# A change to a kernel

A Trainium2 kernel in raw Bass. Each change is traced through the code before it is run; then its result is given, and at the end why.

## The inputs

From the reference program:

~~~python
kernel_name = 'mk_early_fusion_d1_tok_img512_r4_da41ed'
~~~

The reference program's inputs, by name, type and shape:

~~~text
x: float32 [128, 3, 176, 208]
txt: float32 [128, 32, 128]
L0_tok_W: float32 [128, 768]
L0_tok_b: float32 [128]
L0_tok_cls_token: float32 [1, 1, 128]
L0_tok_pos_emb: float32 [1, 144, 1]
L0_attn_We1: float32 [128, 256]
L0_attn_be1: float32 [256]
L0_attn_We2: float32 [256, 128]
L0_attn_be2: float32 [128]
L0_attn_Wk1: float32 [128, 256]
L0_attn_bk1: float32 [256]
L0_attn_Wk2: float32 [256, 128]
L0_attn_bk2: float32 [128]
L0_ffn_Wr: float32 [128, 8]
L0_ffn_W1: float32 [8, 128, 512]
L0_ffn_b1: float32 [8, 512]
L0_ffn_W2: float32 [8, 512, 128]
L0_ffn_b2: float32 [8, 128]
~~~

## The kernel

This version passes the check below. Parts that the changes do not touch are left out, as marked.

~~~python
import concourse.bass as bass
from concourse import mybir
from contextlib import ExitStack
import numpy as np
IMGS = 128
PATCHES = 143
TXT = 32
TOK = 1 + PATCHES + TXT
HALF = TOK // 2
D = 128
PK = 6
PAIRS = IMGS // 2
SIDE = 112
REST = TOK - SIDE
STARTS = (0, TOK + REST, SIDE)
WIDE = STARTS[1] + 128
HTW = 416
XD = D + 8
JUNK = -1e30
HID = 256
DA = 64
E = 8
F = 512
FT = F // 128
CAP = 1024
CH = CAP // 128
COLS = 2 * IMGS
BLK = COLS // 128
EPS = 1e-5
GRP = 128 // E
FOLDS = 4
GN = HALF * COLS // GRP
LATE = 8
EARLY = PAIRS - LATE
PARTS = (2 * SIDE * EARLY // GRP, 2 * REST * EARLY // GRP, 2 * SIDE * LATE // GRP, 2 * REST * LATE // GRP)
HI_BITS = 14
LO_BITS = 16
HI_STEPS = HI_BITS // 2
STEPS = (HI_BITS + LO_BITS) // 2
LOOK = 5
HE = E // 2
RING = 3
TW = HALF + 2
def fusion_program(nc, x, txt, tok_w, tok_b, cls, pos, w_up, b_up, w_e2, w_e2t, b_e2, b_e2t, w_kq, b_kq,
# ... lines 45 to 47 left out
    ALU = mybir.AluOpType
    ACT = mybir.ActivationFunctionType
    AX = mybir.AxisListType
    out_pairs = out.rearrange("(t m) n d -> t m n d", m=2)
    rows_dram = out.rearrange("i n d -> (i n) d")
    xm_dram = nc.dram_tensor("xm_dram", (IMGS * TOK, D), mybir.dt.float32, kind="Internal").ap()
    xm_pairs = xm_dram.rearrange("(t m n) d -> t m n d", m=2, n=TOK)
    ab_dram = [nc.dram_tensor(name, (E, SIDE, 2, n), mybir.dt.float32, kind="Internal").ap()
               for name, n in (("ab_early", EARLY), ("ab_late", LATE))]
    rest_dram = [nc.dram_tensor(name, (E, 2 * REST, n), mybir.dt.float32, kind="Internal").ap()
                 for name, n in (("rest_early", EARLY), ("rest_late", LATE))]
    ctx = ExitStack()
    with ctx:
        def sb(name, shape, dt=f32):
            return ctx.enter_context(nc.sbuf_tensor(name, shape, dt))
        def sem(name):
            return ctx.enter_context(nc.semaphore(name))
        ident_s = sb("ident_s", [128, 128])
# ... lines 66 to 84 left out
        bup_s = sb("bup_s", [128, 4])
        we2_s = sb("we2_s", [128, 2, XD])
        be2_s = sb("be2_s", [128, XD])
        we2t_s = sb("we2t_s", [D, 2, 128])
        be2t_s = sb("be2t_s", [D, 128])
        turn_w = sb("turn_w", [128, XD])
        wkq_s = sb("wkq_s", [128, 2, 128])
        bkq_s = sb("bkq_s", [128, 1])
        wr_s = sb("wr_s", [D, E])
        sizes = (PK * D, PK * D, PK * 2 * PATCHES, PK * 2 * PATCHES, 4 * TOK, 4 * TOK)
# ... lines 95 to 102 left out
        w1_s = sb("w1_s", [D, E, F])
        b1_s = sb("b1_s", [128, E, FT])
        w2_s = sb("w2_s", [128, E, FT, D])
        b2_s = sb("b2_s", [128, E, D])
        xs = sb("xs", [128, 2, PK, 2 * PATCHES])
        xs_hi, xs_lo = [p.rearrange("p (k n) -> p k n", k=PK) for p in part[2:4]]
        shared = sb("shared", [128, 2 * FT * 512])
        hid = shared[:, 0:4 * WIDE].rearrange("p (m n) -> p m n", m=4)
        hT = shared[:, 4 * WIDE:4 * WIDE + 2 * HTW].rearrange("p (k n) -> p k n", k=2)
        at = 4 * WIDE + 2 * HTW
        h0 = shared[:, at:at + 6 * XD].rearrange("p (k c d) -> p k c d", k=2, c=3)
        at += 6 * XD
        prob = shared[:, at:at + 3 * TOK].rearrange("p (c k) -> p c k", c=3)
        st1 = sb("st1", [128, 3, 6])
        mv1 = sb("mv1", [128, 3, 2])
        rs1 = sb("rs1", [128, 2, 3])
        xn = sb("xn", [128, 3, D])
        xnT_hi = sb("xnT_hi", [D, 2 * TOK], f32r)
        xnT_lo = sb("xnT_lo", [D, 2 * TOK], f32r)
        hid_hi, hid_lo = [p.rearrange("p (m n) -> p m n", m=2) for p in part[4:6]]
        kT = sb("kT", [DA, 2 * TOK])
        qT = sb("qT", [DA, WIDE])
        emb = sb("emb", [128, 3, XD])
        nmax = sb("nmax", [128, 3])
        rsum = sb("rsum", [128, 3])
        rinv = sb("rinv", [128, 3])
        side_T = sb("side_T", [SIDE, 3, 128])
        rest_T = sb("rest_T", [128, 3, 128])
        h1 = sb("h1", [128, 2, 3, XD])
        st2 = sb("st2", [128, 3, 6])
        mv2 = sb("mv2", [128, 3, 2])
        rs2 = sb("rs2", [128, 2, 3])
        shift = sb("shift", [128, 2, 3])
        minus_s = sb("minus_s", [128, 3])
# ... lines 137 to 179 left out
        first = sb("first", [128, BLK, E])
# ... lines 181 to 187 left out
        CT = CH * 128
# ... lines 189 to 196 left out
        B = [ctx.enter_context(nc.psum_tensor(f"bank{n}", [128, 512], f32)) for n in range(8)]
# ... lines 198 to 223 left out
        s_kq = sem("kq_done")
        s_k = sem("kT_ready")
        s_q = sem("qT_ready")
        s_em = sem("emb_done")
        s_emb = sem("emb_ready")
        s_sc = sem("scores_done")
# ... lines 230 to 308 left out
        NW = 14
        NL = 10
        def slot16(t, par):
            return 8 * (t - par) + 16
        def slot96(t, par):
            return 48 * (t - par) + 96
        def wait(eng, s, value):
            if not isinstance(value, int) or value > 0:
                eng.wait_ge(s, value)
        def steps(eng, step):
            for t in range(-3, 2):
                step(t, t % 2)
            with eng.Fori(2, PAIRS - 7, 2) as i:
                step(i, 0)
                step(i + 1, 1)
            for t in range(PAIRS - 6, PAIRS + 1):
                step(t, t % 2)
        def there(t):
            return not isinstance(t, int) or 0 <= t < PAIRS
        def product(pe, to, w_hi, w_lo, x_hi, x_lo, start, stop):
            pe.matmul(to, w_lo, x_hi, start=start, stop=False)
            pe.matmul(to, w_hi, x_hi, start=False, stop=False)
            return pe.matmul(to, w_hi, x_lo, start=False, stop=stop)
        def looked_up(e):
            return B[6:8] if e < LOOK else B[0:2]
        def table_bank(k):
            return B[5 - k % 2][:, 0:2 * BLK * (HALF + 1)].rearrange("p (e b n) -> p e b n", e=2, b=BLK)
        def chunk(rows, c):
            return rows[:, STARTS[c]:STARTS[c] + 128]
        UP = [B[2], B[3], B[4], B[6]]
        REST_AT = (0, 2, 1)
        block = ctx.enter_context(nc.Block())
        @block.sync
        def _(sp):
            def load_x(t, par):
                wait(sp, s_xl, 2 * t - 2)
                sp.dma_start(xs[:, par], x[t]).then_inc(s_x[par], 16)
            def load_txt(t, par):
                wait(sp, s_t0, t - 1)
                sp.dma_start(hT[:, par, 1 + PATCHES:1 + PATCHES + 2 * TXT], txt[t]).then_inc(s_txt[par], 16)
            def store_rows(to, rows, done):
                for m, at, n, c, token in ((0, 0, SIDE, 0, 0), (1, 0, SIDE - 1, 1, 1), (1, SIDE - 1, 1, 1, 0),
                                           (0, 0, REST, 2, SIDE), (1, REST, TXT, 2, 1 + PATCHES),
                                           (1, REST + TXT, REST - TXT, 2, SIDE)):
                    sp.dma_start(to[m, token:token + n], rows[at:at + n, c, 0:D]).then_inc(done, 16)
            def store(t, par):
                wait(sp, s_h1, t + 1)
                store_rows(out_pairs[t], h1[:, par], s_out[par])
            def store_xm(t, par):
                wait(sp, s_xm, t + 1)
                store_rows(xm_pairs[t], xm[:, par], s_xs[par])
# ... lines 360 to 363 left out
            for dst, src in ((tokb_s[:], tok_b), (cls_s[:], cls), (wr_s[:], wr), (turn_w[:, 0:D], ident),
                             (pos_s[:], pos), (ident_s[:], ident), (wup_s[:], w_up), (bup_s[:], b_up),
                             (we2_s[:, :, 0:D], w_e2), (we2t_s[:], w_e2t), (be2_s[:, 0:D], b_e2),
                             (be2t_s[:], b_e2t), (wkq_s[:], w_kq), (bkq_s[:], b_kq)):
# ... lines 368 to 372 left out
            def to_scratch(part, pairs):
                for m in range(2):
                    sp.dma_start(ab_dram[part][:, :, m].rearrange("e p t -> p e t"), lg[0:SIDE, :, m, pairs]
                                 ).then_inc(b_ls, 16)
                sp.dma_start(rest_dram[part].rearrange("e p t -> p e t"), lg[:, :, 2, pairs]
                             ).then_inc(b_ls, 16)
            def by_group(part):
                sp.wait_ge(b_ls, 48 * (part + 1))
                a, b, c = sum(PARTS[0:2 * part]), sum(PARTS[0:2 * part + 1]), sum(PARTS[0:2 * part + 2])
                sp.dma_start(lgs[:, a:b], ab_dram[part].rearrange("e p c t -> e (p c t)").rearrange(
                    "e (k n) -> (e k) n", k=GRP)).then_inc(b_ll, 16)
                sp.dma_start(lgs[:, b:c], rest_dram[part].rearrange("e p t -> e (p t)").rearrange(
                    "e (k n) -> (e k) n", k=GRP)).then_inc(b_ll, 16)
            def by_row(part, first, n):
                ab, rest = ab_dram[part], rest_dram[part]
                low = SIDE - HALF
                for k, m, to, rows in ((0, 0, 0, ab[:, 0:HALF, 0]), (0, 1, 0, ab[:, SIDE - 1:SIDE, 1]),
                                       (0, 1, 1, ab[:, 0:HALF - 1, 1]), (1, 0, 0, ab[:, HALF:SIDE, 0]),
                                       (1, 1, 0, ab[:, HALF - 1:SIDE - 1, 1]), (1, 0, low, rest[:, 0:REST]),
                                       (1, 1, low, rest[:, REST + TXT:2 * REST]),
                                       (1, 1, HALF - TXT, rest[:, REST:REST + TXT])):
                    at = (2 * k + m) * PAIRS + first
                    sp.dma_start(lg_rows[to:to + rows.shape[1], :, at:at + n], rows.rearrange("e p t -> p e t")
                                 ).then_inc(b_lr, 16)
            def step(t, par):
                if there(t + 5):
                    load_x(t + 5, 1 - par)
                if there(t + 4):
                    load_txt(t + 4, par)
                if there(t - 1):
                    store_xm(t - 1, 1 - par)
                if there(t):
                    store(t, par)
                if isinstance(t, int) and t == PAIRS - 4:
                    sp.wait_ge(s_lg, EARLY)
                    to_scratch(0, slice(0, EARLY))
                if isinstance(t, int) and t == PAIRS - 3:
                    by_group(0)
# ... lines 411 to 417 left out
        def _(pe):
            pe.wait_ge(s_wl, 1)
            def project(t, par, half):
                pe.wait_ge(s_xl, 2 * t + 1 + half)
                if half == 0:
                    wait(pe, s_h0, t - 1)
                for k in range(3 * half, 3 * half + 3):
                    last = product(pe, B[par][:, 0:2 * PATCHES], tokw_hi[:, k, :], tokw_lo[:, k, :],
                                   xs_hi[:, k, :], xs_lo[:, k, :], k == 0, k == PK - 1)
                last.then_inc(s_pj[half], 1)
            def centre_router():
                pe.wait_ge(s_w, 16 * NW)
                pe.wait_ge(s_const, 1)
                pe.matmul(B[5][:, 0:E], ones_s[:], wr_s[:], start=True, stop=True).then_inc(s_cs, 1)
                pe.wait_ge(s_wc, 1)
                for m in range(2):
                    pe.matmul(B[7][:, m * E:(m + 1) * E], we2t_s[:, m, :], turn_w[:, D:XD], start=True, stop=True)
                pe.matmul(B[7][:, 2 * E:3 * E], be2t_s[:], turn_w[:, D:XD], start=True, stop=True
                          ).then_inc(s_ew, 1)
            def turn_h(t, par):
                pe.wait_ge(s_hT, t + 1)
                if isinstance(t, int) and t == 0:
                    centre_router()
                    pe.wait_ge(s_wl, 2)
                    pe.wait_ge(s_ht0, 1)
                for c in range(3):
                    last = pe.matmul(B[par][:, c * XD:(c + 1) * XD], chunk(hT[:, par], c), turn_w[:],
                                     start=True, stop=True)
                last.then_inc(s_t0, 1)
            def turn_xn(t):
                pe.wait_ge(s_xn, t + 1)
                for c, rows in ((0, SIDE), (1, SIDE), (2, 128)):
                    last = pe.transpose(B[6][:, STARTS[c]:STARTS[c] + rows], xn[0:rows, c, :],
                                        ident_s[0:rows, 0:rows])
                last.then_inc(s_t1, 1)
            def up(t):
                pe.wait_ge(s_xnl, t + 1)
                for m in range(4):
                    product(pe, UP[m][:, 0:2 * TOK], wup_hi[:, m, :], wup_lo[:, m, :], xnT_hi[:],
                            xnT_lo[:], True, True).then_inc(s_up, 1)
            def keys(t):
                for m in range(2):
                    pe.wait_ge(s_rl[m], t + 1)
                    last = product(pe, B[2][:, 0:2 * TOK], wkq_hi[:, m, :], wkq_lo[:, m, :],
                                   hid_hi[:, m, :], hid_lo[:, m, :], m == 0, m == 1)
                last.then_inc(s_kq, 1)
            def embed(t):
                pe.wait_ge(s_ra, 4 * t + 4)
                wait(pe, s_h1, t)
                if isinstance(t, int) and t == 0:
                    pe.wait_ge(s_ex, 1)
                for c in range(3):
                    for m in range(2):
                        last = pe.matmul(B[7][:, c * XD:(c + 1) * XD],
                                         chunk(hid[:, 2 + m, :], c),
                                         we2_s[:, m, :], start=(m == 0), stop=(m == 1))
                last.then_inc(s_em, 1)
            def scores(t):
                pe.wait_ge(s_k, t + 1)
                pe.wait_ge(s_q, t + 1)
                for m in range(2):
                    last = pe.matmul(B[4][:, m * TOK:(m + 1) * TOK], chunk(qT, m),
                                     kT[:, m * TOK:(m + 1) * TOK], start=True, stop=True)
                last.then_inc(s_sc, 1)
                for m, at, key, n in ((0, 0, 0, TOK), (1, 0, STARTS[1], SIDE), (1, SIDE, TOK, REST)):
                    first = SIDE + m * REST
                    last = pe.matmul(B[5][m * REST:(m + 1) * REST, at:at + n], qT[:, first:first + REST],
                                     kT[:, key:key + n], start=True, stop=True)
                last.then_inc(s_sc, 1)
            def turn_prob(t):
                flat = prob[:].rearrange("p c k -> p (c k)")
                for c in range(3):
                    pe.wait_ge(s_exp, 3 * t + 1 + c)
                    at = c * TOK + (REST if c == 1 else 0)
                    pe.transpose(B[2][0:SIDE, c * 128:(c + 1) * 128], flat[:, at:at + SIDE], ident_s[:])
                    if c == 1:
                        pe.transpose(B[3][:, REST:REST + 128], flat[:, SIDE:SIDE + 2 * REST], ident_s[:])
                for m, to in ((0, 128 + REST), (1, 0)):
                    last = pe.matmul(B[3][m * REST:(m + 1) * REST, to:to + REST], prob[:, 2, SIDE:TOK],
                                     ident_s[:, m * REST:(m + 1) * REST], start=True, stop=True)
                last.then_inc(s_ta, 1)
            def attend(t):
                pe.wait_ge(s_emb, t + 1)
                pe.wait_ge(s_pa, t + 1)
                pe.wait_ge(s_pd, t + 1)
                for m in range(2):
                    to = B[7][:, m * XD:(m + 1) * XD]
                    pe.matmul(to, side_T[:, m, :], emb[0:SIDE, m, :], start=True, stop=False)
                    pe.matmul(to, rest_T[:, REST_AT[m], :], emb[:, 2, :], start=False, stop=True)
                for m in range(2):
                    pe.matmul(B[7][m * REST:(m + 1) * REST, 2 * XD:3 * XD], side_T[:, 2, m * REST:(m + 1) * REST],
                              emb[0:SIDE, m, :], start=True, stop=False)
                pe.matmul(B[7][:, 2 * XD:3 * XD], rest_T[:, REST_AT[2], :], emb[:, 2, :], start=False,
                          stop=True).then_inc(s_o, 1)
            def step(t, par):
                if there(t):
                    keys(t)
                    embed(t)
                    scores(t)
                if there(t + 3):
                    project(t + 3, 1 - par, 0)
                if there(t + 2):
                    turn_h(t + 2, par)
                if there(t):
                    turn_prob(t)
                if there(t + 1):
                    turn_xn(t + 1)
                if there(t):
                    attend(t)
                if there(t + 1):
                    up(t + 1)
                if there(t + 3):
                    project(t + 3, 1 - par, 1)
            steps(pe, step)
            pe.wait_ge(s_const, 2)
            def turn_spread(n):
                pe.wait_ge(b_sp, n)
                pe.transpose(B[n % 2][:, 0:128], spread[:], ident_s[:]).then_inc(b_sT, 1)
            turn_spread(1)
            turn_spread(2)
            pe.matmul(B[3][:, 2:3], group_s[:], rows_s[:], start=True, stop=False)
            with pe.Fori(1, STEPS + 1) as i:
                pe.wait_ge(b_mk, i)
# ... lines 541 to 556 left out
            def prefixes(g):
                if g:
                    pe.wait_ge(b_ch, 2)
                for w, ready in enumerate((b_eq, b_gt)):
                    for e in range(g * HE, (g + 1) * HE):
                        pe.wait_ge(ready, e + 1)
                        for b in range(BLK):
                            at = (e % 2 * BLK + b) * HALF
                            last = pe.matmul(B[2 * w + e % HE // 2][:, at:at + HALF],
                                             gteq[:, w, e, b * 128:(b + 1) * 128], upto_b[:], start=True, stop=True)
                        if e % 2:
                            last.then_inc(b_px, 1)
            def ranks_before_columns(g):
                pe.wait_ge(b_to, 4 * g + 4)
                if g:
                    pe.wait_ge(b_ta, 2)
                to = B[4][:, 0:4 * HE].rearrange("p (w e b) -> p w e b", w=2, e=HE)
                pe.matmul(to[:, :, :, 0], before_b[:], totals[:, g, :, :, 0], start=True, stop=True)
                pe.matmul(to[:, :, :, 1], before_b[:], totals[:, g, :, :, 1], start=True, stop=False)
                pe.matmul(to[:, :, :, 1], ones_b[:], totals[:, g, :, :, 0], start=False, stop=True)
                for b in range(BLK):
                    last = pe.matmul(B[4][:, 4 * HE:5 * HE], ones_b[:], totals[:, g, 1, :, b],
                                     start=(b == 0), stop=(b == BLK - 1))
                last.then_inc(b_pf, 1)
            def prefix_changes(k):
                pe.wait_ge(b_ch, k + 1)
                if k >= 2:
                    pe.wait_ge(b_ta, k - 1)
                of, to = chosen[:, k % 2], table_bank(k)
                pe.matmul(to[:, :, 0, 0:HALF], change_b, of[:, :, 0, :], start=True, stop=True)
                pe.matmul(to[:, :, 1, 0:HALF], change_b, of[:, :, 1, :], start=True, stop=False)
                pe.matmul(to[:, :, 1, 0:HALF], wrap_b, of[:, :, 0, :], start=False, stop=True)
                pe.matmul(to[:, :, 0, HALF], last_b, of[:, :, 0, HALF - 1], start=True, stop=True)
                pe.matmul(to[:, :, 1, HALF], last_b, of[:, :, 1, HALF - 1], start=True, stop=False)
                pe.matmul(to[:, :, 1, HALF], first_b, of[:, :, 0, HALF - 1], start=False, stop=True
                          ).then_inc(b_df, 1)
# ... lines 593 to 631 left out
            def val_logits(e):
                pe.wait_ge(c_gT, 2 * e + 2)
                for c in range(CH):
                    last = pe.matmul(B[0][:, c:c + 1], gT[:, e % 2, c, :], wr_s[:, e:e + 1],
                                     start=True, stop=True)
                last.then_inc(c_v, 1)
            def expert_up(n):
                e, q = n // 2, n % 2
                pe.wait_ge(c_gp, e + 1)
                for f in range(FT):
                    k = n * FT + f
                    cols = slice(f * 128, (f + 1) * 128)
                    if k >= 4:
                        pe.wait_ge(c_ge, k - 3)
                    product(pe, B[2 + k % 4][:, :], w1_hi[:, e % 2, cols], w1_lo[:, e % 2, cols],
                            gT_hi[:, e % 2, 4 * q:4 * q + 4, :], gT_lo[:, e % 2, 4 * q:4 * q + 4, :],
                            True, True).then_inc(c_up, 1)
# ... lines 649 to 677 left out
        def _(act):
            def round_x(t, par, half):
                act.wait_ge(s_x[par], slot16(t, par))
                wait(act, s_pj[half], t)
                part = slice(3 * half, 3 * half + 3)
                act.copy(xs_hi[:, part, :], xs[:, par, part, :]).then_inc(s_xh, 1)
            def keep_hT(t, par):
                act.wait_ge(s_pj[1], t + 1)
                act.wait_ge(s_txt[par], slot16(t, par))
                wait(act, s_t0, t - 1)
                to = hT[:, par, 1:1 + 2 * (TOK + TXT - 1)].rearrange("p (m n) -> p m n", m=2)
                act.activation(to[:, :, 0:PATCHES],
                               B[par][:, 0:2 * PATCHES].rearrange("p (m n) -> p m n", m=2),
                               ACT.Identity, bias=tokb_s[:]).then_inc(s_hT, 1)
            def relus(t):
                for m in range(4):
                    act.wait_ge(s_up, 4 * t + 1 + m)
                    wait(act, s_rl[m] if m < 2 else s_em, t)
                    act.activation(hid[:, m, 0:2 * TOK], UP[m][:, 0:2 * TOK], ACT.Relu,
                                   bias=bup_s[:, m:m + 1]).then_inc(s_ra, 1)
                    if m < 2:
                        act.wait_ge(s_ra, 4 * t + 1 + m)
                        wait(act, s_kq, t)
                        act.copy(hid_hi[:, m, :], hid[:, m, 0:2 * TOK]).then_inc(s_rh, 1)
            def keep_k(t):
                act.wait_ge(s_kq, t + 1)
                wait(act, s_sc, 2 * t)
                act.activation(kT[:], B[2][0:DA, 0:2 * TOK], ACT.Identity,
                               bias=bkq_s[0:DA, :]).then_inc(s_k, 1)
            def normalise_h1(t, par):
                act.wait_ge(s_sh, t + 1)
                wait(act, s_xs[par], slot96(t - 2, par))
                for c in range(3):
                    last = act.activation(xm[:, par, c, :], h1[:, par, c, 0:D], ACT.Identity,
                                          bias=shift[:, 1, c:c + 1], scale=rs2[:, 1, c:c + 1])
                last.then_inc(s_xm, 1)
            def exps(t):
                wait(act, s_ta, t)
                wait(act, s_ri, t)
                for c in range(3):
                    if c != 1:
                        act.wait_ge(s_nm, 2 * t + 1 + c // 2)
                    scored = B[4][:, c * TOK:(c + 1) * TOK] if c < 2 else B[5][:, 0:TOK]
                    act.activation(prob[:, c, :], scored, ACT.Exp, bias=nmax[:, c:c + 1],
                                   accum_out=rsum[:, c:c + 1]).then_inc(s_exp, 1)
            def keep_side_T(t):
                act.wait_ge(s_ta, t + 1)
                wait(act, s_o, t)
                act.copy(side_T[:], B[2][0:SIDE, 0:384].rearrange("p (c q) -> p c q", c=3)).then_inc(s_pa, 1)
            def keep_xnT(t):
                act.wait_ge(s_t1, t + 1)
                wait(act, s_up, 4 * t)
                act.copy(xnT_hi[:], B[6][:, 0:2 * TOK]).then_inc(s_xnT, 1)
            def step(t, par):
                if there(t + 2):
                    keep_hT(t + 2, par)
                if there(t):
                    keep_k(t)
                if there(t - 1):
                    normalise_h1(t - 1, 1 - par)
                if there(t + 3):
                    round_x(t + 3, 1 - par, 1)
                if there(t):
                    exps(t)
                    keep_side_T(t)
                if there(t + 1):
                    keep_xnT(t + 1)
                if there(t + 4):
                    round_x(t + 4, par, 0)
                if there(t + 1):
                    relus(t + 1)
# ... lines 749 to 756 left out
            act.wait_ge(b_ll, 64)
            act.activation(prs[:], lgs[:], ACT.Exp, bias=ngown[:]).then_inc(b_ps, 1)
            def count(numbers, i):
                act.activation(reach[:, 2, :], numbers, ACT.Sign, bias=cand[:, 2:3], scale=-1.0,
                               accum_out=cnt[:, 2:3]).then_inc(b_cs, 1)
                act.wait_ge(b_fo, i)
                act.activation(folded[:], B[4][:, 0:GN // FOLDS], ACT.Identity,
                               accum_out=cnt[:, 1:2]).then_inc(b_cf, 1)
# ... lines 765 to 783 left out
            def keep_totals(g):
                for n in range(4):
                    act.wait_ge(b_px, 4 * g + n + 1)
                    act.copy(totals[:, g, n // 2, n % 2 * 2:n % 2 * 2 + 2, :],
                             B[n][:, 0:2 * BLK * HALF].rearrange("p (e b n) -> p e b n", e=2, b=BLK)[:, :, :, HALF - 1]
                             ).then_inc(b_to, 1)
            def keep_table(k):
                act.wait_ge(b_df, k + 1)
                act.copy(table[:, 2 * k:2 * k + 2, :, 0:HALF + 1], table_bank(k)).then_inc(b_ta, 1)
# ... lines 793 to 798 left out
            def keep_gT(e):
                if e >= 2:
                    act.wait_ge(c_gp, e - 1)
                    act.wait_ge(c_v, e - 1)
                for q in range(2):
                    act.wait_ge(c_t, 2 * e + q + 1)
                    act.copy(gT[:, e % 2, 4 * q:4 * q + 4, :], B[q][:].rearrange("p (c n) -> p c n", c=4)
                             ).then_inc(c_gT, 1)
                act.wait_ge(c_v, e + 1)
                act.activation(vexp[:, e, :], B[0][:, 0:CH], ACT.Exp, bias=ngmax[:, e:e + 1]
                               ).then_inc(c_ve, 1)
            act.wait_ge(s_w2, 16 * NL)
            keep_gT(0)
            for n in range(2 * E):
                if n >= 2:
                    act.wait_ge(c_dn, n - 1)
                for f in range(FT):
                    k = n * FT + f
                    act.wait_ge(c_up, k + 1)
                    act.activation(act1[:, n % 2, f, :], B[2 + k % 4][:, :], ACT.Gelu,
                                   bias=b1_s[:, n // 2, f:f + 1]).then_inc(c_ge, 1)
                if n % 2 == 0 and n // 2 + 1 < E:
                    keep_gT(n // 2 + 1)
        @block.vector
        def _(dve):
            dve.memset(ones_s[:], 1.0)
            dve.memset(ones_b[:], 1.0)
            dve.memset(half_s[:], -0.5)
            dve.memset(eps_s[:], EPS)
            dve.memset(rest_T[:], 0.0)
            dve.memset(hid[:, 2:4, 2 * TOK:WIDE], 0.0)
            dve.memset(hT[:, :, 2 * TOK:WIDE], 0.0)
            dve.memset(qT[:, 2 * TOK:WIDE], 0.0)
            dve.memset(minus_s[:], -1.0).then_inc(s_const, 1)
            dve.wait_ge(s_wt, 16)
            dve.tensor_copy(tokw_hi[:], tokw_s[:]).then_inc(s_wh, 1)
            dve.wait_ge(s_wh, 1)
            dve.tensor_tensor(tokw_lo[:], tokw_s[:], tokw_hi[:].bitcast(f32), ALU.subtract).then_inc(s_wl, 1)
            dve.wait_ge(s_w, 16 * NW)
            split = ((wup_s, wup_hi, wup_lo), (wkq_s, wkq_hi, wkq_lo))
            for w, w_hi, w_lo in split:
                last = dve.tensor_copy(w_hi[:], w[:])
            last.then_inc(s_wh, 1)
            dve.wait_ge(s_wh, 2)
            for w, w_hi, w_lo in split:
                last = dve.tensor_tensor(w_lo[:], w[:], w_hi[:].bitcast(f32), ALU.subtract)
            last.then_inc(s_wl, 1)
            dve.wait_ge(s_cs, 1)
            dve.scalar_tensor_tensor(out=turn_w[:, D:XD], in0=B[5][:, 0:E], scalar=-1.0 / D, in1=wr_s[:],
                                     op0=ALU.mult, op1=ALU.add).then_inc(s_wc, 1)
            dve.wait_ge(s_ew, 1)
            dve.tensor_copy(we2_s[:, :, D:XD], B[7][:, 0:2 * E].rearrange("p (m e) -> p m e", m=2))
            dve.tensor_copy(be2_s[:, D:XD], B[7][:, 2 * E:3 * E]).then_inc(s_ex, 1)
            dve.wait_ge(s_ex, 1)
            def split_hid1(t):
                dve.wait_ge(s_rh, 2 * t + 2)
                dve.tensor_tensor(hid_lo[:, 1, :], hid[:, 1, 0:2 * TOK], hid_hi[:, 1, :].bitcast(f32),
                                  ALU.subtract).then_inc(s_rl[1], 1)
            def split_xnT(t):
                dve.wait_ge(s_xnT, t + 1)
                dve.tensor_tensor(xnT_lo[:], B[6][:, 0:2 * TOK], xnT_hi[:].bitcast(f32),
                                  ALU.subtract).then_inc(s_xnl, 1)
            def keep_q(t):
                dve.wait_ge(s_kq, t + 1)
                wait(dve, s_sc, 2 * t)
                dve.tensor_scalar(qT[:, 0:2 * TOK], B[2][DA:2 * DA, 0:2 * TOK], bkq_s[DA:2 * DA, :], None,
                                  ALU.add).then_inc(s_q, 1)
            def keep_emb(t):
                dve.wait_ge(s_em, t + 1)
                wait(dve, s_o, t)
                dve.tensor_tensor(emb[:], B[7][:, 0:3 * XD].rearrange("p (c d) -> p c d", c=3),
                                  be2_s[:].unsqueeze(1).to_broadcast([128, 3, XD]),
                                  ALU.add).then_inc(s_emb, 1)
            def maxima(t):
                wait(dve, s_exp, 3 * t)
                dve.wait_ge(s_sc, 2 * t + 1)
                dve.tensor_reduce(nmax[:, 0:2], B[4][:, 0:2 * TOK].rearrange("p (c k) -> p c k", c=2),
                                  AX.X, ALU.max, negate=True).then_inc(s_nm, 1)
                dve.wait_ge(s_sc, 2 * t + 2)
                dve.tensor_reduce(nmax[:, 2:3], B[5][:, 0:TOK], AX.X, ALU.max, negate=True).then_inc(s_nm, 1)
            def stats(rows, st, s_st):
                for c in range(3):
                    last = dve.bn_stats(st[:, c, :], rows[:, c, 0:D])
                last.then_inc(s_st, 1)
            def mean_variance(t, st, mv, s_st, used, s_mv):
                dve.wait_ge(s_const, 1)
                if used is not None:
                    wait(dve, used, t)
                dve.wait_ge(s_st, t + 1)
                for c in range(3):
                    last = dve.bn_aggr(mv[:, c, :], st[:, c, :])
                last.then_inc(s_mv, 1)
            def turned(par):
                return B[par][:, 0:3 * XD].rearrange("p (c d) -> p c d", c=3)
            def stats_h0(t, par):
                wait(dve, s_xn, t)
                dve.wait_ge(s_t0, t + 1)
                stats(turned(par), st1, s_st1)
            def normalise_h0(t, par):
                wait(dve, s_t1, t)
                dve.wait_ge(s_r1[1], t + 1)
                for c in range(3):
                    last = dve.tensor_scalar(xn[:, c, :], turned(par)[:, c, 0:D], mv1[:, c, 0:1],
                                             rs1[:, 1, c:c + 1], ALU.subtract, ALU.mult)
                last.then_inc(s_xn, 1)
            def keep_h0(t, par):
                dve.wait_ge(s_t0, t + 1)
                wait(dve, s_h1, t - 1)
                dve.tensor_tensor(h0[:, par], turned(par), pos_s[:], ALU.add).then_inc(s_h0, 1)
            def keep_rest_T(t):
                dve.wait_ge(s_ta, t + 1)
                wait(dve, s_o, t)
                flat = rest_T[:].rearrange("p c q -> p (c q)")
                dve.tensor_copy(flat[0:REST, 0:192], B[3][0:REST, REST:REST + 192])
                dve.tensor_copy(flat[REST:128, 192:384], B[3][REST:128, 0:192]).then_inc(s_pd, 1)
                dve.reciprocal(rinv[:], rsum[:]).then_inc(s_ri, 1)
            def residual(t, par):
                dve.wait_ge(s_ri, t + 1)
                wait(dve, s_out[par], slot96(t - 2, par))
                wait(dve, s_xm, t - 1)
                wait(dve, s_lg, t - 1)
                dve.wait_ge(s_o, t + 1)
                for c in range(3):
                    last = dve.scalar_tensor_tensor(out=h1[:, par, c, :], in0=B[7][:, c * XD:(c + 1) * XD],
                                                    scalar=rinv[:, c:c + 1], in1=h0[:, par, c, :],
                                                    op0=ALU.mult, op1=ALU.add)
                last.then_inc(s_h1, 1)
                dve.wait_ge(s_h1, t + 1)
                stats(h1[:, par], st2, s_st2)
                mean_variance(t, st2, mv2, s_st2, s_sh, s_mv2)
            def step(t, par):
                if there(t):
                    keep_q(t)
                    maxima(t)
                if there(t):
                    keep_emb(t)
                if there(t + 2):
                    stats_h0(t + 2, par)
                if there(t):
                    keep_rest_T(t)
                if there(t + 2):
                    mean_variance(t + 2, st1, mv1, s_st1, None, s_mv1)
                if there(t + 1):
                    split_xnT(t + 1)
                if there(t):
                    residual(t, par)
                if there(t + 1):
                    split_hid1(t + 1)
                if there(t + 2):
                    normalise_h0(t + 2, par)
                    keep_h0(t + 2, par)
                if isinstance(t, int) and t == PAIRS - 3:
                    dve.wait_ge(s_lg, EARLY)
                    dve.tensor_reduce(pmax[:, 0], lg[:, :, :, 0:EARLY], AX.XY, ALU.max)
# ... lines 953 to 962 left out
            dve.memset(rows_s[:], GN / 2)
            dve.tensor_scalar(ngroup_s[:], group_s[:], -0.5, None, ALU.mult).then_inc(s_const, 1)
            dve.wait_ge(s_const, 2)
            dve.wait_ge(s_lg, PAIRS)
# ... lines 967 to 978 left out
            def start_search(bits):
                step = 1 << (bits - 2)
                dve.memset(bit[:], float(step))
                for k in range(3):
                    dve.memset(lift[:, k:k + 1], (k + 1) * step / 4)
                    dve.memset(base[:, k:k + 1], (k + 1) * step / 4 - (k == 2) / 2)
                    last = dve.memset(cand[:, k:k + 1], (k + 1) * step - (k == 2) / 2)
                last.then_inc(b_in, 1)
            def count(numbers):
                dve.tensor_scalar(reach[:, 1, :], numbers, cand[:, 1:2], None, ALU.is_ge).then_inc(b_mk, 1)
                dve.tensor_scalar(reach[:, 0, :], numbers, cand[:, 0:1], None, ALU.is_ge, ALU.add,
                                  accum_out=cnt[:, 0:1]).then_inc(b_ct, 1)
            def search(numbers, t, first, last):
                def step(i, ends):
                    dve.wait_ge(b_tt, i)
                    dve.tensor_scalar(met[:], B[3][:, 0:3], float(CAP), None, ALU.is_ge, ALU.add,
                                      accum_out=gain[:]).then_inc(b_kb, 1)
                    dve.wait_ge(b_kb, i)
                    dve.scalar_tensor_tensor(out=cand[:], in0=gain[:].to_broadcast([128, 3]), scalar=bit[:],
                                             in1=base[:], op0=ALU.mult, op1=ALU.add).then_inc(b_ca, 1)
                    dve.scalar_tensor_tensor(out=t, in0=gain[:], scalar=bit[:], in1=t, op0=ALU.mult,
                                             op1=ALU.add).then_inc(b_tu, 1)
                    dve.wait_ge(b_ca, i)
                    if not ends:
                        count(numbers)
                    dve.wait_ge(b_tu, i)
                    dve.tensor_scalar(bit[:], bit[:], 0.25, None, ALU.mult)
                    dve.tensor_scalar(lift[:], lift[:], 0.25, None, ALU.mult).then_inc(b_nx, 1)
                    dve.wait_ge(b_nx, i)
                    dve.scalar_tensor_tensor(out=base[:], in0=lift[:], scalar=t, in1=low[:], op0=ALU.add,
                                             op1=ALU.add).then_inc(b_ba, 1)
                    dve.wait_ge(b_ba, i)
                count(numbers)
# ... lines 1012 to 1043 left out
            def compare(g):
                for to, op, ready in ((eq, ALU.is_equal, b_eq), (gt, ALU.is_gt, b_gt)):
                    for e in range(g * HE, (g + 1) * HE):
                        dve.tensor_scalar(to[:, e, :], prb[:, e, :], limit[:, e:e + 1], None, op).then_inc(ready, 1)
            def first_ranks(g):
                dve.wait_ge(b_pf, g + 1)
# ... lines 1050 to 1075 left out
            def columns_begun(e):
                if e >= 2:
                    dve.wait_ge(b_lo, e - 1)
                for b in range(BLK):
                    last = dve.tensor_scalar(begun[:, e % 2, b, :], rank_u[:], first[:, b, e:e + 1], None,
                                             ALU.is_ge)
                last.then_inc(b_be, 1)
# ... lines 1083 to 1118 left out
            def split_inputs(e):
                if e >= 2:
                    dve.wait_ge(c_up, 2 * FT * (e - 1))
                dve.tensor_copy(w1_hi[:, e % 2, :], w1_s[:, e, :])
                dve.wait_ge(c_gT, 2 * e + 2)
                dve.tensor_copy(gT_hi[:, e % 2], gT[:, e % 2]).then_inc(c_hr, 1)
                dve.wait_ge(c_hr, e + 1)
                dve.tensor_tensor(w1_lo[:, e % 2, :], w1_s[:, e, :], w1_hi[:, e % 2, :].bitcast(f32), ALU.subtract)
                dve.tensor_tensor(gT_lo[:, e % 2], gT[:, e % 2], gT_hi[:, e % 2].bitcast(f32),
                                  ALU.subtract).then_inc(c_gp, 1)
            def values(e):
                dve.wait_ge(c_ve, e + 1)
                dve.tensor_scalar(val[:, e, :], vexp[:, e, :], pinv[:, e:e + 1], None, ALU.mult
                                  ).then_inc(c_va, 1)
            def weigh(n):
# ... lines 1134 to 1137 left out
                dve.tensor_tensor(y[:, n % 4], B[6 + n % 2][:].rearrange("p (c d) -> p c d", c=4),
                                  b2_s[:, e, :].unsqueeze(1).to_broadcast([128, 4, D]),
                                  ALU.add).then_inc(c_yb, 1)
                dve.wait_ge(c_yb, n + 1)
                dve.wait_ge(c_va, e + 1)
# ... lines 1143 to 1159 left out
        def _(pool):
            pool.wait_ge(s_const, 1)
            def split_x(t, par, half):
                pool.wait_ge(s_xh, 2 * t + 1 + half)
                part = slice(3 * half, 3 * half + 3)
                pool.tensor_tensor(xs_lo[:, part, :], xs[:, par, part, :], xs_hi[:, part, :].bitcast(f32),
                                   ALU.subtract).then_inc(s_xl, 1)
            def split_hid0(t):
                pool.wait_ge(s_rh, 2 * t + 1)
                pool.tensor_tensor(hid_lo[:, 0, :], hid[:, 0, 0:2 * TOK], hid_hi[:, 0, :].bitcast(f32),
                                   ALU.subtract).then_inc(s_rl[0], 1)
            def rstd(t, mv, rs, s_r):
                pool.tensor_tensor(rs[:, 0, :], mv[:, :, 1], eps_s[:, 0:3], ALU.add).then_inc(s_r[0], 1)
                pool.wait_ge(s_r[0], t + 1)
                pool.tensor_tensor(rs[:, 1, :], rs[:, 0, :], half_s[:, 0:3], ALU.pow).then_inc(s_r[1], 1)
            def shifts(t):
                pool.tensor_tensor(shift[:, 0, :], mv2[:, :, 0], minus_s[:], ALU.mult).then_inc(s_mm, 1)
                pool.wait_ge(s_mm, t + 1)
                pool.wait_ge(s_r2[1], t + 1)
                pool.tensor_tensor(shift[:, 1, :], shift[:, 0, :], rs2[:, 1, :], ALU.mult).then_inc(s_sh, 1)
            def keep_logits(t, par):
                pool.wait_ge(s_r2[1], t + 1)
                at = bass.ds(t, 1) if not isinstance(t, int) else slice(t, t + 1)
                pool.tensor_tensor(lg[:, :, :, at].rearrange("p e c t -> p c (e t)"), h1[:, par, :, D:XD],
                                   rs2[:, 1, :].unsqueeze(2).to_broadcast([128, 3, E]), ALU.mult
                                   ).then_inc(s_lg, 1)
            def step(t, par):
                if there(t + 3):
                    split_x(t + 3, 1 - par, 1)
                if there(t + 4):
                    split_x(t + 4, par, 0)
                if there(t + 2):
                    pool.wait_ge(s_mv1, t + 3)
                    wait(pool, s_xn, t + 2)
                    rstd(t + 2, mv1, rs1, s_r1)
                if there(t + 1):
                    split_hid0(t + 1)
                if there(t):
                    pool.wait_ge(s_mv2, t + 1)
                    wait(pool, s_xm, t)
                    rstd(t, mv2, rs2, s_r2)
                    shifts(t)
                    keep_logits(t, par)
            split_x(0, 0, 0)
            steps(pool, step)
            for par in range(2):
                pool.wait_ge(s_xs[par], 96 * (PAIRS // 2))
                pool.wait_ge(s_out[par], 96 * (PAIRS // 2))
            def gather(e):
                pool.wait_ge(b_ro, e + 1)
                if e >= RING:
                    pool.wait_ge(c_t, 2 * (e - RING) + 2)
                for c in range(CH):
                    pool.indirect_dma_start(out=g[:, e % RING, c, :], out_offset=None, in_=xm_dram,
                                            in_offset=bass.IndirectOffsetOnAxis(ap=row[:, e, c:c + 1], axis=0)
                                            ).then_inc(c_g[e % RING], 16)
            def add_rows(n):
                e, q = n // 2, n % 2
                pool.wait_ge(c_y, n + 1)
                if q == 0 and e >= 1:
                    pool.wait_ge(c_sc[(e - 1) % 2], 16 * CH * ((e - 1) // 2 + 1))
                for c in range(4):
                    pool.indirect_dma_start(out=rows_dram, in_=y[:, n % 4, c, :], in_offset=None,
                                            out_offset=bass.IndirectOffsetOnAxis(
                                                ap=row[:, e, 4 * q + c:4 * q + c + 1], axis=0),
                                            compute_op=ALU.add).then_inc(c_sc[e % 2], 16)
            for e in range(RING):
                gather(e)
# ... lines 1228 to 1234 left out
def kernel(x, txt, L0_tok_W, L0_tok_b, L0_tok_cls_token, L0_tok_pos_emb, L0_attn_We1, L0_attn_be1,
# ... lines 1236 to 1240 left out
    def a(v):
        return np.asarray(v)
    def tiles(v, n):
        return v.reshape((n, 128) + v.shape[1:]).swapaxes(0, 1)
    p = a(x).reshape(PAIRS, 2, 3, 11, 16, 13, 16).transpose(0, 4, 6, 2, 1, 3, 5)
    p = p.reshape(PAIRS, PK, 128, 2, PATCHES).transpose(0, 2, 1, 3, 4)
    first = SIDE - 1
# ... lines 1248 to 1253 left out
    for at in (0, 128 - TXT):
# ... lines 1255 to 1293 left out
    args = [nc.dram_tensor(k, v.shape, mybir.dt.from_np(v.dtype), kind="ExternalInput").ap()
            for k, v in ins.items()]
    out = nc.dram_tensor("out", (IMGS, TOK, D), mybir.dt.float32, kind="ExternalOutput").ap()
# ... lines 1297 to 1300 left out
~~~

## The check

Each version is built for the chip and then run in the instruction-level simulator with its race detector on. The run must end, and the outputs must be finite and agree with the reference within bounds. A version can fail by a data race, a semaphore race, a deadlock, NaN or inf, wrong values, a read of memory that it has not written, or a refusal by the build. The simulator fills memory that was never written with NaN and refuses most reads of bytes that still belong to an earlier tile.

## Change 1, to the kernel above

~~~diff
--- before.py
+++ after.py
@@ -112,7 +112,8 @@
         at = 4 * WIDE + 2 * HTW
         h0 = shared[:, at:at + 6 * XD].rearrange("p (k c d) -> p k c d", k=2, c=3)
         at += 6 * XD
-        prob = shared[:, at:at + 3 * TOK].rearrange("p (c k) -> p c k", c=3)
+        prob_flat = shared[:, at:at + 3 * TOK + REST]
+        prob = prob_flat[:, 0:3 * TOK].rearrange("p (c k) -> p c k", c=3)
         st1 = sb("st1", [128, 3, 6])
         mv1 = sb("mv1", [128, 3, 2])
         rs1 = sb("rs1", [128, 2, 3])
@@ -120,8 +121,8 @@
         xnT_hi = sb("xnT_hi", [D, 2 * TOK], f32r)
         xnT_lo = sb("xnT_lo", [D, 2 * TOK], f32r)
         hid_hi, hid_lo = [p.rearrange("p (m n) -> p m n", m=2) for p in part[4:6]]
-        kT = sb("kT", [DA, 2 * TOK])
-        qT = sb("qT", [DA, WIDE])
+        kT = sb("kT", [128, SIDE + TOK])
+        qT = sb("qT", [128, WIDE])
         emb = sb("emb", [128, 3, XD])
         nmax = sb("nmax", [128, 3])
         rsum = sb("rsum", [128, 3])
@@ -333,6 +334,8 @@
             return B[6:8] if e < LOOK else B[0:2]
         def table_bank(k):
             return B[5 - k % 2][:, 0:2 * BLK * (HALF + 1)].rearrange("p (e b n) -> p e b n", e=2, b=BLK)
+        def attended(c):
+            return B[5][:, 0:XD] if c == 1 else B[7][:, c * XD:(c + 1) * XD]
         def chunk(rows, c):
             return rows[:, STARTS[c]:STARTS[c] + 128]
         UP = [B[2], B[3], B[4], B[6]]
@@ -477,37 +480,33 @@
                 pe.wait_ge(s_q, t + 1)
                 for m in range(2):
                     last = pe.matmul(B[4][:, m * TOK:(m + 1) * TOK], chunk(qT, m),
-                                     kT[:, m * TOK:(m + 1) * TOK], start=True, stop=True)
+                                     kT[:, m * SIDE:m * SIDE + TOK], start=True, stop=True)
                 last.then_inc(s_sc, 1)
-                for m, at, key, n in ((0, 0, 0, TOK), (1, 0, STARTS[1], SIDE), (1, SIDE, TOK, REST)):
-                    first = SIDE + m * REST
-                    last = pe.matmul(B[5][m * REST:(m + 1) * REST, at:at + n], qT[:, first:first + REST],
-                                     kT[:, key:key + n], start=True, stop=True)
-                last.then_inc(s_sc, 1)
+                pe.matmul(B[5][:, 0:TOK], chunk(qT, 2), kT[:, 0:TOK], start=True, stop=True).then_inc(s_sc, 1)
             def turn_prob(t):
-                flat = prob[:].rearrange("p c k -> p (c k)")
                 for c in range(3):
                     pe.wait_ge(s_exp, 3 * t + 1 + c)
                     at = c * TOK + (REST if c == 1 else 0)
-                    pe.transpose(B[2][0:SIDE, c * 128:(c + 1) * 128], flat[:, at:at + SIDE], ident_s[:])
+                    pe.transpose(B[2][0:SIDE, c * 128:(c + 1) * 128], prob_flat[:, at:at + SIDE], ident_s[:])
                     if c == 1:
-                        pe.transpose(B[3][:, REST:REST + 128], flat[:, SIDE:SIDE + 2 * REST], ident_s[:])
+                        pe.transpose(B[3][:, REST:REST + 128], prob_flat[:, SIDE:SIDE + 2 * REST], ident_s[:])
                 for m, to in ((0, 128 + REST), (1, 0)):
-                    last = pe.matmul(B[3][m * REST:(m + 1) * REST, to:to + REST], prob[:, 2, SIDE:TOK],
+                    at = 2 * TOK + SIDE - m * REST
+                    last = pe.matmul(B[3][:, to:to + REST], prob_flat[:, at:at + 128],
                                      ident_s[:, m * REST:(m + 1) * REST], start=True, stop=True)
                 last.then_inc(s_ta, 1)
             def attend(t):
                 pe.wait_ge(s_emb, t + 1)
                 pe.wait_ge(s_pa, t + 1)
+                for m in range(2):
+                    pe.matmul(attended(m), side_T[:, m, :], emb[0:SIDE, m, :], start=True, stop=False)
                 pe.wait_ge(s_pd, t + 1)
                 for m in range(2):
-                    to = B[7][:, m * XD:(m + 1) * XD]
-                    pe.matmul(to, side_T[:, m, :], emb[0:SIDE, m, :], start=True, stop=False)
-                    pe.matmul(to, rest_T[:, REST_AT[m], :], emb[:, 2, :], start=False, stop=True)
+                    pe.matmul(attended(m), rest_T[:, REST_AT[m], :], emb[:, 2, :], start=False, stop=True)
                 for m in range(2):
-                    pe.matmul(B[7][m * REST:(m + 1) * REST, 2 * XD:3 * XD], side_T[:, 2, m * REST:(m + 1) * REST],
+                    pe.matmul(attended(2)[m * REST:(m + 1) * REST], side_T[:, 2, m * REST:(m + 1) * REST],
                               emb[0:SIDE, m, :], start=True, stop=False)
-                pe.matmul(B[7][:, 2 * XD:3 * XD], rest_T[:, REST_AT[2], :], emb[:, 2, :], start=False,
+                pe.matmul(attended(2), rest_T[:, REST_AT[2], :], emb[:, 2, :], start=False,
                           stop=True).then_inc(s_o, 1)
             def step(t, par):
                 if there(t):
@@ -702,8 +701,10 @@
             def keep_k(t):
                 act.wait_ge(s_kq, t + 1)
                 wait(act, s_sc, 2 * t)
-                act.activation(kT[:], B[2][0:DA, 0:2 * TOK], ACT.Identity,
-                               bias=bkq_s[0:DA, :]).then_inc(s_k, 1)
+                for m, to, first, n in ((0, 0, 0, TOK), (1, SIDE, TOK, TOK), (1, 0, STARTS[1], SIDE)):
+                    last = act.activation(kT[m * DA:(m + 1) * DA, to:to + n], B[2][0:DA, first:first + n],
+                                          ACT.Identity, bias=bkq_s[0:DA, :])
+                last.then_inc(s_k, 1)
             def normalise_h1(t, par):
                 act.wait_ge(s_sh, t + 1)
                 wait(act, s_xs[par], slot96(t - 2, par))
@@ -828,7 +829,9 @@
             dve.memset(rest_T[:], 0.0)
             dve.memset(hid[:, 2:4, 2 * TOK:WIDE], 0.0)
             dve.memset(hT[:, :, 2 * TOK:WIDE], 0.0)
-            dve.memset(qT[:, 2 * TOK:WIDE], 0.0)
+            dve.memset(qT[:], 0.0)
+            dve.memset(kT[:], 0.0)
+            dve.memset(prob_flat[:, 3 * TOK:], 0.0)
             dve.memset(minus_s[:], -1.0).then_inc(s_const, 1)
             dve.wait_ge(s_wt, 16)
             dve.tensor_copy(tokw_hi[:], tokw_s[:]).then_inc(s_wh, 1)
@@ -861,8 +864,11 @@
             def keep_q(t):
                 dve.wait_ge(s_kq, t + 1)
                 wait(dve, s_sc, 2 * t)
-                dve.tensor_scalar(qT[:, 0:2 * TOK], B[2][DA:2 * DA, 0:2 * TOK], bkq_s[DA:2 * DA, :], None,
-                                  ALU.add).then_inc(s_q, 1)
+                for m in range(2):
+                    last = dve.tensor_scalar(qT[m * DA:(m + 1) * DA, m * TOK:(m + 1) * TOK],
+                                             B[2][DA:2 * DA, m * TOK:(m + 1) * TOK], bkq_s[DA:2 * DA, :], None,
+                                             ALU.add)
+                last.then_inc(s_q, 1)
             def keep_emb(t):
                 dve.wait_ge(s_em, t + 1)
                 wait(dve, s_o, t)
@@ -919,7 +925,7 @@
                 wait(dve, s_lg, t - 1)
                 dve.wait_ge(s_o, t + 1)
                 for c in range(3):
-                    last = dve.scalar_tensor_tensor(out=h1[:, par, c, :], in0=B[7][:, c * XD:(c + 1) * XD],
+                    last = dve.scalar_tensor_tensor(out=h1[:, par, c, :], in0=attended(c),
                                                     scalar=rinv[:, c:c + 1], in1=h0[:, par, c, :],
                                                     op0=ALU.mult, op1=ALU.add)
                 last.then_inc(s_h1, 1)
@@ -1188,12 +1194,12 @@
                     split_x(t + 3, 1 - par, 1)
                 if there(t + 4):
                     split_x(t + 4, par, 0)
+                if there(t + 1):
+                    split_hid0(t + 1)
                 if there(t + 2):
                     pool.wait_ge(s_mv1, t + 3)
                     wait(pool, s_xn, t + 2)
                     rstd(t + 2, mv1, rs1, s_r1)
-                if there(t + 1):
-                    split_hid0(t + 1)
                 if there(t):
                     pool.wait_ge(s_mv2, t + 1)
                     wait(pool, s_xm, t)
~~~

### Trace

1. Hunks in order (TOK=176, SIDE=112, REST=64, XD=136, WIDE=368, STARTS=(0,240,112)).
 - `prob_flat` names 592 columns of `shared`; `prob` is its first 528.
 - `kT` goes from [64,352] to [128,288], `qT` from [64,368] to [128,368].
 - `attended(c)` puts chunk 1 in B[5][:,0:136], chunks 0 and 2 in B[7].
 - `scores` uses K=128, with one matmul into B[5][:,0:176].
 - `turn_prob` makes two M=128 matmuls into B[3].
 - `attend` splits its side and rest loops, moving the wait on `s_pd` between them.
 - `keep_k` becomes three activations with one `s_k` increment.
 - Three initial memsets are new or widened.
 - `keep_q` becomes two block writes with one `s_q`.
 - `residual` reads `attended(c)`.
 - Pool runs `split_hid0(t+1)` before `rstd(t+2)`.

2. Bounds of `prob_flat`. `at` is 4*368 + 2*416 + 6*136 = 3120, and 3120 + 592 = 3712, below the 4096 columns of `shared`. The next line printed is `st1`, so `at` places nothing after `prob`. The pad, columns 528 to 591, is zeroed by `dve.memset(prob_flat[:, 3 * TOK:], 0.0)` ahead of `s_const`; PE waits for `s_const` 1 in `centre_router`, before `turn_prob(0)`. Other views of `shared` in omitted lines are not guessed at. `kT` shrinks per partition and `qT` keeps its size, so there is no space question.

3. Contents of `kT`. The tuples write rows 0:64, columns 0:176 with image 0 keys; rows 64:128, columns 112:288 with image 1 keys 0..175; and rows 64:128, columns 0:112 from B[2] columns 240:352, which are image 1 keys 64..175. Rows 64:128, columns 0:176 therefore hold keys 64..175, then 0..63. Rows 0:64, columns 176:288 stay at the memset zero.

4. Contents of `qT`. `keep_q` fills rows 0:64, columns 0:176 and rows 64:128, columns 176:352; all the rest is zero and is never rewritten. `chunk(qT,0)` is image 0 above zeros. `chunk(qT,1)`, columns 240:368, is zeros above image 1, ending in 16 zero columns. `chunk(qT,2)`, columns 112:240, has 64 image 0 rows, then 64 image 1 rows.
 Do the products match the old scores? B[4] for m=1 uses `kT[:,112:288]`, image 1 keys in natural order. B[5] rows 64:128 get keys 64..175, then 0..63, just as the removed tuples (240, SIDE) and (TOK, REST) gave. Every cross term is zero times a written finite value. The results match.

5. Order of the memsets against first writes. `keep_q(0)` overwrites `qT` on the same engine; the Trainium skill warns that VectorE order alone does not give visibility. DVE passes `dve.wait_ge(s_const, 1)` in `mean_variance(0)` at step -2, before `keep_q(0)`. For `kT`, ACT waits for `s_kq`, which follows PE's waits on `s_wl` and `s_const`, and DVE raises these behind the memsets. The increment sits on a later memset of a FIFO engine. Both are ordered.

6. Is the shifted activation legal? It reads B[2][0:64] with `bkq_s[0:64]` and writes SBUF rows 64:128. Starts 0 and 64 with 64 partitions are quadrant starts; dim 0 is one plain row step, as the Trainium skill's SBUF page requires. `keep_q` already shifted rows 64:128 to 0:64 on VectorE. The skill states no rule requiring a ScalarE output to keep its input's start partition, so a small uncertainty remains. The three outputs are disjoint, and `s_k` rises on the last in ACT's FIFO queue. For reuse, `wait(act, s_sc, 2 * t)` covers all three: two increments per pair remain, and at t=5 the wait is 10, both parts of `scores(4)`.
 ACT touches B[2] quadrants 0 and 1 while DVE touches 2 and 3, which the PSUM page allows.

7. `turn_prob`. For m=0, `at`=464: columns 464..527 are the last 64 keys and 528..591 zeros; against `ident_s[:,0:64]`, B[3][:,192:256] has the wanted block in rows 0:64 and zeros below. For m=1, `at`=400: wanted keys land in rows 64:128 of B[3][:,0:64], and rows 0:64 hold finite surplus. Could surplus be consumed? `keep_rest_T` reads B[3][0:64,64:256] and B[3][64:128,0:192]; neither includes it. The transpose occupies columns 64:192, disjoint from both matmuls.

8. B[5] now has a second life within each pair. Before `attend(t)` writes it, DVE's max and ACT's exp must be finished: `exps` c=2 waits for `s_nm` 2t+2, and PE waited for `s_exp` 3t+3 in `turn_prob`. Then `residual(t)` reads B[5] after `s_o` t+1, carried by PE's last matmul; matmuls complete in order.
 Can `scores(t+1)` overwrite it too early? `embed(t+1)` precedes it on PE and waits `s_h1` for t+1, raised by the third residual instruction. With t=0, `scores(1)` thus follows `s_h1`>=1. For t=63 the next B[5] writer is in the tail, behind `pe.wait_ge(s_const, 2)`, which DVE raises after its steps. The router's early use of B[5] is finished before `scores(0)`: `embed(0)` waits for `s_ex`. No collision results.

9. Accumulation flags in `attend`. Open together are group 0 in B[7] and group 1 in B[5], different banks. Group 0 takes its rest matmul before group 2's `start=True` in B[7], so clearing the bank's bits hurts nothing. Group 2 starts on rows 0:64 and 64:128, different quadrants, then accumulates over 128 rows. Moving `s_pd` later leaves `rest_T` guarded, as only matmuls behind that wait read it; `s_emb` still precedes the B[7] write. `residual` has one PSUM tensor input, with `h0` in SBUF.

10. Pool order: can `split_hid0(t+1)` now wait on something behind `rstd(t+2)`? It needs `s_rh` 2t+3, hence ACT `relus(t+1)`, PE `up(t+1)`, DVE `split_xnT(t+1)`. `turn_xn(t+1)` needs `s_xn` t+2, from `normalise_h0(t+1)` and `rstd(t+1)`, Pool's step t-1. On DVE, only `normalise_h0(t+2)` waits for `rstd(t+2)`, and it comes after `split_xnT(t+1)`. PE's `project(t+3,0)` needs `s_h0` t+2, step t-1; ACT's `round_x(t+4,0)` needs that projection; `normalise_h1(t-1)` needs `shifts(t-1)`, also step t-1. At t=-1, `split_hid0(0)` depends on `rstd(0)` from step -2. At t=62 no `rstd(64)` exists. No cycle forms.

11. Forecast: the riskiest new access is the reuse of B[5] for attended chunk 1, closed before the write by `s_exp` and after the read by `wait(pe, s_h1, t)` in `embed`. The zero blocks, pad and Pool order also hold on every trip traced. The change should pass; the partition-shifting activation is the chief remaining doubt.

Verdict before the run: it passes the check (chance of passing: 88 in 100).

### Result

The version passed the check. It also gave the right result on a Trainium2 chip.

## Why change 1 passed

A near version failed with a data race:

~~~text
PsumBankConflict: PSUM bank conflict (core 0): Activation READ(bank2) and the earlier DVE READ(bank2) both use PSUM bank 2, partitions 0-31, and nothing orders them: the earlier instruction is DVE instruction #45 and engine Activation is only synchronized with DVE instructions through #38.
[cut]
~~~

From that version to this one:

~~~diff
--- before.py
+++ after.py
@@ -702,7 +702,7 @@
                 act.wait_ge(s_kq, t + 1)
                 wait(act, s_sc, 2 * t)
-                for m in range(2):
-                    last = act.activation(kT[m * DA:(m + 1) * DA, m * SIDE:m * SIDE + TOK],
-                                          B[2][0:DA, m * TOK:(m + 1) * TOK], ACT.Identity, bias=bkq_s[0:DA, :])
+                for m, to, first, n in ((0, 0, 0, TOK), (1, SIDE, TOK, TOK), (1, 0, STARTS[1], SIDE)):
+                    last = act.activation(kT[m * DA:(m + 1) * DA, to:to + n], B[2][0:DA, first:first + n],
+                                          ACT.Identity, bias=bkq_s[0:DA, :])
                 last.then_inc(s_k, 1)
             def normalise_h1(t, par):
@@ -866,8 +866,8 @@
                 wait(dve, s_sc, 2 * t)
                 for m in range(2):
-                    dve.tensor_scalar(qT[m * DA:(m + 1) * DA, m * TOK:(m + 1) * TOK],
-                                      B[2][DA:2 * DA, m * TOK:(m + 1) * TOK], bkq_s[DA:2 * DA, :], None, ALU.add)
-                dve.tensor_scalar(kT[DA:2 * DA, 0:SIDE], B[2][0:DA, STARTS[1]:2 * TOK], bkq_s[0:DA, :], None,
-                                  ALU.add).then_inc(s_q, 1)
+                    last = dve.tensor_scalar(qT[m * DA:(m + 1) * DA, m * TOK:(m + 1) * TOK],
+                                             B[2][DA:2 * DA, m * TOK:(m + 1) * TOK], bkq_s[DA:2 * DA, :], None,
+                                             ALU.add)
+                last.then_inc(s_q, 1)
             def keep_emb(t):
                 dve.wait_ge(s_em, t + 1)
~~~

The place most easily broken is the copy of image 1's last 112 keys out of `B[2][0:DA, ...]`. `keep_k` on ScalarE and `keep_q` on VectorE both wait for `s_kq` at t + 1, and nothing printed orders one against the other, so they must stay in different quadrants of bank 2.

The tuple `(1, 0, STARTS[1], SIDE)` gives that copy to ScalarE. All three activations then read partitions 0-63, while both `tensor_scalar` calls read `B[2][DA:2 * DA, ...]`, partitions 64-127.

In the near version VectorE also read `B[2][0:DA, STARTS[1]:2 * TOK]` to fill `kT[DA:2 * DA, 0:SIDE]`. The message reports two reads, by Activation and DVE, of bank 2, partitions 0-31, with Activation synchronised with DVE only through #38 while the read is #45. It names no source lines. Counted from 1 without waits, the printed VectorE instructions make #38 `split_hid1(0)`, which `keys(0)` waits for through `s_rl[1]`, and #45 that third call of `keep_q(0)`, the only one in the old `keep_q` reaching those partitions.

The rule is on the PSUM page and in the message: two engines in one bank and quadrant need an order, even read against read. The page measured such reads as an error with wrong data; no chip run of the near version is shown.

The other new reuse, `B[5]` for chunk 1, is closed by the `s_exp` waits in `turn_prob` and by `wait(pe, s_h1, t)` in `embed`.

The trace in hindsight. Step 6 decided it: "ACT touches B[2] quadrants 0 and 1 while DVE touches 2 and 3" is the separation that the near version lacked.

The recounts agree: 3120 + 592 = 3712 of 4096 columns, `at` 464 and 400 in `turn_prob`, an `s_sc` wait of 10 at t=5, and 16 zero columns ending `chunk(qT,1)`.

Step 6's doubt about an activation writing partitions 64-127 from partitions 0-63 is settled, since the version also gave the right result on the chip. Step 2 left other views of `shared` in omitted lines unjudged; step 8's account of the tail rests partly on such lines.

To carry over. When a copy out of PSUM moves between VectorE and ScalarE, list the bank and 32-partition quadrants that each engine then reads, and look for a wait between any two that share both, reads included.
